# A change to a kernel

A Trainium2 kernel in raw Bass. Each change is traced through the code before it is run; then its result is given, and at the end why.

## The inputs

From the reference program:

~~~python
kernel_name = 'mk_flamingo_gated_d1_seqx_r8_0d9f3b'
~~~

The reference program's inputs, by name, type and shape:

~~~text
x: float32 [16, 64, 256]
ctx_2048: float32 [16, 64, 256]
g_xattn: float32 [1]
g_ffn: float32 [1]
L0_xattn_wq: float32 [256, 2048]
L0_xattn_wk: float32 [256, 512]
L0_xattn_wv: float32 [256, 512]
L0_xattn_wo: float32 [2048, 256]
L0_xattn_wk_ctx: float32 [256, 512]
L0_xattn_wv_ctx: float32 [256, 512]
L0_xattn_q_norm_w: float32 [128]
L0_xattn_k_norm_w: float32 [128]
L0_ffn_gate_w: float32 [256, 768]
L0_ffn_up_w: float32 [256, 768]
L0_ffn_down_w: float32 [768, 256]
L0_ffn_gate_scale: float32 [768]
L0_ffn_up_scale: float32 [768]
L0_ffn_down_scale: float32 [256]
~~~

## The kernel

This version passes the check below. Parts that the changes do not touch are left out, as marked.

~~~python
import math
from contextlib import ExitStack
import numpy as np
import concourse.bass as bass
from concourse import mybir
BATCHES, LEN, HID = 16, 64, 256
HEADS, GROUPS, DIM = 16, 4, 128
FF = 768
P = 128
TILES = BATCHES // 2
STEPS = TILES * GROUPS
HPG = HEADS // GROUPS
GW = HPG * DIM
KC = HID // P
FC = FF // P
HALF = DIM // 2
LN_EPS = 1e-5
RMS_EPS = 1e-6
MASKED = -1e30
FF_IN_SCALE = 64.0
E4M3_MIN_NORMAL = 2.0 ** -6
E4M3_ROUNDER = 1.5 * 2.0 ** 20
E4M3_OVERFLOW = 2.0 ** 120 / 460.0 * 256.0
EXPONENT_BITS = 0x7F800000
C_COS, C_SIN, C_MASK, C_ID, C_ALL = 0, DIM, 2 * DIM, 2 * DIM + LEN, 2 * DIM + LEN + P
S_KW, S_GATES, S_GATE, S_UP, S_ALL = 0, 1, 3, 3 + FC, 3 + 2 * FC
KV_KINDS = ("k_ctx", "k_self", "v_ctx", "v_self")
CHUNKS = [("kv", 0), ("kv", 1), ("q", 0), ("kv", 2), ("kv", 3), ("q", 1), ("q", 2), ("q", 3),
          ("gate", 0), ("gate", 1), ("up", 0), ("up", 1),
          ("o", 0), ("o", 1), ("o", 2), ("o", 3), ("down", 0), ("down", 1)]
FF_CHUNKS = [c for c in CHUNKS if c[0] in ("gate", "up", "down")]
WIDE = 4
NATIVE_TILES = {"kv": (3, 3, 3, 3), "q": (2, 2, 2, 2), "o": (3, 3, 2, 2)}
SPLIT_AT = {5: [("q", 0)], 6: [("q", 1), ("kv", 0)], 8: [("q", 2), ("kv", 1)], 9: [("q", 3), ("kv", 2)], 10: [("kv", 3)],
            11: [("o", 2)], 12: [("o", 3)], 13: [("o", 0)], 14: [("o", 1)]}
HIGH_PART_AT = {3: ("q", 0), 4: ("q", 1), 5: ("kv", 0), 6: ("q", 2), 7: ("kv", 1), 8: ("q", 3), 9: ("kv", 2), 10: ("kv", 3),
                11: ("o", 2), 12: ("o", 3), 13: ("o", 0), 14: ("o", 1)}
SPLIT_ORDER = [c for at in sorted(SPLIT_AT) for c in SPLIT_AT[at]]
ROUND_AT = {0: 0, 1: 1, 2: 2, 3: 3, 4: 4, 7: 5}
NAN_AT = 4
TOKENS_SPLIT_FROM = min(NATIVE_TILES["kv"][1::2] + NATIVE_TILES["q"])
TOKENS_RAW_UNTIL = max(NATIVE_TILES["kv"][1::2] + NATIVE_TILES["q"])
CTX_SPLIT_FROM = min(NATIVE_TILES["kv"][0::2])
FF_LATE = {4 * t + 6 + n: (t, piece) for t in range(TILES) for n, piece in enumerate((0, 1, 2, None))}
ROTATE_FIRST = tuple(k for k in range(12, STEPS) if k % GROUPS in (3, 0))
SHORT_OF_VECTOR = (3, STEPS + 1)
SCALE_DOWN_AT = {STEPS - 2 - FC + c: c for c in range(FC)}
LAST_STEP = STEPS + 7
WARM_MATMULS, WARM_COLS, KEEP_WARM = 11, 384, 4
MASK_COPIED_FROM, MASK_COPIED_UNTIL = 12, STEPS - GROUPS
def native(kind, i, t):
    return t < NATIVE_TILES[kind][i]
def mask_copied(s):
    return MASK_COPIED_FROM <= s < MASK_COPIED_UNTIL
def native_output(s):
    return native("o", s % GROUPS, s // GROUPS)
def outputs_split(s):
    return sum(not native_output(i) for i in range(s + 1))
def outputs_raw(s):
    return sum(native_output(i) for i in range(s + 1))
def build(nc, x, ctx_in, wq, wk, wv, wo, wk_ctx, wv_ctx,
          gate_w, up_w, down_w, down_scale, norm_rows, columns, constants, out):
    f32, f32r, f16, bf16, u32 = (mybir.dt.float32, mybir.dt.float32r, mybir.dt.float16, mybir.dt.bfloat16,
                                 mybir.dt.uint32)
    ALU, ACT, AX = mybir.AluOpType, mybir.ActivationFunctionType, mybir.AxisListType
    with ExitStack() as stack:
        def sb(name, shape, dt=f32):
            return stack.enter_context(nc.sbuf_tensor(name, shape, dt))
        def bank(name):
            return stack.enter_context(nc.psum_tensor(name, [P, 512], f32))
        def sem(name):
            return stack.enter_context(nc.semaphore(name))
        const = sb("const", [P, C_ALL])
        mask = sb("mask", [P, LEN], bf16)
        ident_bf = sb("ident_bf", [P, P], bf16)
        mask_all = sb("mask_all", [P, P])
        ident = const[:, C_ID:C_ID + P]
        minus_half = sb("minus_half", [P, HPG])
        rope = sb("rope", [P, 4, DIM])
# ... lines 80 to 85 left out
        down_rows = sb("down_rows", [P, HID])
        x_sb = sb("x_sb", [P, TILES, HID])
        ctx_t = sb("ctx_t", [P, 2, KC, P])
        xn = sb("xn", [P, HID])
        stage = sb("stage", [P, len(FF_CHUNKS), FF])
        with nc.sbuf_tensor("kv_raw", [P, 4, KC, GW], f32) as kv_raw, \
                nc.sbuf_tensor("q_raw", [P, GROUPS, KC, GW], f32) as q_raw, \
                nc.sbuf_tensor("o_raw", [P, GROUPS, HPG, HID], f32) as o_raw:
            raw = {"kv": kv_raw, "q": q_raw, "o": o_raw}
        kv_lo = sb("kv_lo", [P, 4, KC, GW], f32r)
        q_lo = sb("q_lo", [P, GROUPS, KC, GW], f32r)
# ... lines 97 to 99 left out
        w_o = (sb("o_hi", [P, GROUPS, HPG, HID], f32r), o_lo)
        split = {"kv": w_kv, "q": w_q, "o": w_o}
        w_ff = sb("w_ff", [P, 2, KC, FF], f16)
        w_down = sb("w_down", [P, FC, HID], f32r)
# ... lines 104 to 106 left out
        ff_bad = sb("ff_bad", [P, WIDE], bf16)
        ones_bf = sb("ones_bf", [P, WARM_COLS], bf16)
        xt = [sb(f"xt_{a}", [P, 2, 2 * KC, P], f32r) for a in ("hi", "lo")]
        xt_raw = sb("xt_raw", [P, 2, KC, P])
# ... lines 111 to 113 left out
        q_sin = sb("q_sin", [P, HPG, DIM])
        qt = sb("qt", [P, 2, HPG, LEN])
        k_cos = sb("k_cos", [P, HPG, DIM])
        k_sin = sb("k_sin", [P, HPG, DIM])
# ... lines 118 to 150 left out
        ps_t, ps_q, ps_s, ps_o, ps_f, ps_k, ps_y, ps_p = (
            bank(n) for n in ("ps_transposed", "ps_q", "ps_scores", "ps_attn", "ps_ff", "ps_kv", "ps_y", "ps_probs"))
        UP_BANK = (ps_o, ps_p, ps_y)
        ident_in, const_in, rows_in, small_in, down_rows_in, x0_in, x1_in, x_in = (
            sem(n) for n in ("ident_in", "const_in", "rows_in", "small_in", "down_rows_in", "x0_in", "x1_in", "x_in"))
        ctx_in_sem = [sem(f"ctx_in_{i}") for i in range(2)]
# ... lines 157 to 159 left out
        mask_cleared, mask_filled, mask_set = sem("mask_cleared"), sem("mask_filled"), sem("mask_set")
# ... lines 161 to 187 left out
        q_made, q_squared, q_cos_ready, q_sin_ready, q_rot_ready, ssq_moved, q_scale_ready, q_turned, qt_ready = (
            sem(n) for n in ("q_made", "q_squared", "q_cos_ready", "q_sin_ready", "q_rot_ready", "ssq_moved",
                             "q_scale_ready", "q_turned", "qt_ready"))
        scores_made, max_ready, bias_ready, exp_ready, inv_ready, probs_ready, probs_turned, pt_ready = (
            sem(n) for n in ("scores_made", "max_ready", "bias_ready", "exp_ready", "inv_ready", "probs_ready",
                             "probs_turned", "pt_ready"))
        attn_made, ot_raw_ready, ot_hi_ready, ot_lo_ready, y_made = (
            sem(n) for n in ("attn_made", "ot_raw_ready", "ot_hi_ready", "ot_lo_ready", "y_made"))
        def step(u, k):
            return u * (2 * GROUPS) + k
        def tile(u, m):
            return u * 2 + m
        def is_step(u, k):
            return not isinstance(u, int) or 0 <= step(u, k) < STEPS
        def is_tile(u, m):
            return not isinstance(u, int) or 0 <= tile(u, m) < TILES
        def run_steps(eng, one_step):
            for k in range(LAST_STEP):
                one_step(0, k)
        def at_step(u, k):
            return step(u, k) if isinstance(u, int) else None
        def kv_bank(u, m, j):
            return (ps_k, ps_f, ps_o, ps_p)[j] if first_tile(u, m) else ps_k
        def ff_bank(u, m, piece):
            if tile(u, m) == TILES - 2 and piece == 2:
                return ps_q
            return {0: ps_f, 1: ps_k, 2: ps_s, None: ps_q}[piece] if last_tile(u, m) else ps_f
        def projects_late(u, k):
            return isinstance(u, int) and (step(u, k) < 2 * GROUPS or step(u, k) >= STEPS - GROUPS)
        def tanh_part(u, m, piece):
            if last_tile(u, m) and piece:
                return probs[:, 2 * piece - 2:2 * piece, :]
            return tanh_g[:, :, :]
        def fuse_part(u, m, piece):
            if last_tile(u, m) and piece:
                return k_cos[:, 2 * piece - 2:2 * piece, :]
            return fuse[:, :, :]
        def first_tile(u, m):
            return isinstance(u, int) and tile(u, m) == 0
        def last_tile(u, m):
            return isinstance(u, int) and tile(u, m) == TILES - 1
        def four(ap):
            return ap[:, :].rearrange("p (h d) -> p h d", h=4)
        def rotated(ap):
            return ap.rearrange("p h (f j) -> p h f j", f=2)[:, :, ::-1, :]
        def halves(ap):
            return ap.rearrange("p h (f j) -> p h f j", f=2)
        def over_heads(row):
            return row.unsqueeze(1).broadcast_to([P, HPG, DIM])
        def staged(n):
            return stage[:, FF_CHUNKS.index(CHUNKS[n]), :]
        def raw_chunk(kind, i):
            return raw[kind][:, i].rearrange("p c n -> p (c n)")
        def tokens_split(t):
            return t - TOKENS_SPLIT_FROM + 1
        def context_split(t):
            return t - CTX_SPLIT_FROM + 1
        def x_tile(u, m):
            return x_sb[:, tile(u, m), :]
        block = stack.enter_context(nc.Block())
        @block.sync
        def _(sp):
            x_rows = x.rearrange("(t p) n -> p t n", p=P)
            out_rows = out.rearrange("(t p) n -> p t n", p=P)
            ctx_cols = ctx_in.rearrange("p (t n) -> p t n", t=TILES)
            kv_parts = [wk_ctx, wk, wv_ctx, wv]
            ff_parts = {"gate": gate_w, "up": up_w, "down": down_w}
            def load_chunk(n):
                kind, i = CHUNKS[n]
                if kind == "kv":
                    sp.dma_start(raw_chunk(kind, i), kv_parts[i]).then_inc(chunk_in[n], 16)
                elif kind == "q":
                    sp.dma_start(raw_chunk(kind, i), wq[i]).then_inc(chunk_in[n], 16)
                elif kind == "o":
                    sp.dma_start(raw_chunk(kind, i), wo[i]).then_inc(chunk_in[n], 16)
                else:
                    sp.dma_start(staged(n), ff_parts[kind][i]).then_inc(chunk_in[n], 16)
            def load_context(t):
                if t >= 2:
                    if native("kv", 0, t - 2):
                        sp.wait_ge(kv_made["k_ctx"], t - 1)
                    if native("kv", 2, t - 2):
                        sp.wait_ge(kv_made["v_ctx"], t - 1)
                    if t - 2 >= CTX_SPLIT_FROM:
                        sp.wait_ge(ctx_lo_ready, context_split(t - 2))
                sp.dma_start(ctx_t[:, t % 2, :, :].rearrange("p c n -> p (c n)"), ctx_cols[:, t, :])\
                  .then_inc(ctx_in_sem[t % 2], 16)
            def store_tile(t):
                sp.wait_ge(result_ready, t + 1)
                sp.dma_start(out_rows[:, t, :], x_sb[:, t, :]).then_inc(out_done, 16)
            sp.dma_start(x_sb[:, 0, :], x_rows[:, 0, :]).then_inc(x0_in, 16)
            sp.dma_start(const[:, C_ID:C_ID + P], constants[:, C_ID:C_ID + P]).then_inc(ident_in, 16)
            load_context(0)
            for n in range(2):
                load_chunk(n)
            sp.dma_start(rope[:, :, :].rearrange("p a n -> p (a n)"),
                         norm_rows.rearrange("(a n) -> a n", a=1).broadcast_to([P, 4 * DIM])).then_inc(rows_in, 16)
            sp.dma_start(const[:, 0:C_ID], constants[:, 0:C_ID]).then_inc(const_in, 16)
            load_chunk(2)
            sp.dma_start(small[:, :], columns).then_inc(small_in, 16)
            for n in range(3, 5):
                load_chunk(n)
            sp.dma_start(x_sb[:, 1, :], x_rows[:, 1, :]).then_inc(x1_in, 16)
            load_context(1)
            for n in range(5, len(CHUNKS)):
                if n == CHUNKS.index(("o", 0)):
                    sp.dma_start(x_sb[:, 2:TILES, :], x_rows[:, 2:TILES, :]).then_inc(x_in, 16)
                load_chunk(n)
            sp.dma_start(down_rows[:, :], down_scale.rearrange("(a n) -> a n", a=1).broadcast_to([P, HID]))\
              .then_inc(down_rows_in, 16)
            for t in range(2, TILES):
                load_context(t)
                if t >= 4:
                    store_tile(t - 4)
            for t in range(TILES - 4, TILES):
                store_tile(t)
            sp.wait_ge(out_done, 16 * TILES)
        @block.tensor
        def _(pe):
            def high_passes(dst, lhs, rhs):
                for i in range(KC):
                    for b in range(2):
                        nc.tensor.matmul(dst, lhs(0, i), rhs(b, i), start=(i == 0 and b == 0), stop=False)
            def low_passes(dst, lhs, rhs):
                for i in range(KC):
                    last = nc.tensor.matmul(dst, lhs(1, i), rhs(0, i), start=False, stop=(i == KC - 1))
                return last
            def one_pass(dst, lhs, weights):
                for i in range(KC):
                    last = nc.tensor.matmul(dst, lhs(i), weights[:, i, :], start=(i == 0), stop=(i == KC - 1))
                return last
            def weights_ready(kind, i, t):
                if t == 0:
                    pe.wait_ge(chunk_in[CHUNKS.index((kind, i))], 16)
                if t == NATIVE_TILES[kind][i]:
                    pe.wait_ge(w_lo_ready, SPLIT_ORDER.index((kind, i)) + 1)
            def turn(dst, srcs):
                for i, src in enumerate(srcs):
                    last = nc.tensor.matmul(dst[:, i * P:(i + 1) * P], src, ident, start=True, stop=True,
                                            is_transpose=True)
                return last
# ... lines 329 to 346 left out
            def output_low(u, k):
                if is_step(u, k - 2) and not native_output(k - 2):
                    s0, g0 = k - 2, (k - 2) % GROUPS
                    pe.wait_ge(ot_lo_ready, outputs_split(s0))
                    for h in range(HPG):
                        last = nc.tensor.matmul(ps_y[:, 0:HID], ot_lo[:, h, :], w_o[0][:, g0, h, :], start=False,
                                                stop=(g0 == GROUPS - 1 and h == HPG - 1))
                    last.then_inc(y_made, 1)
            def output_projection(u, k):
                output_high(u, k)
                output_low(u, k)
            def turn_context_keys(u, k):
                m, j = divmod(k, GROUPS)
                if j == 1 and is_tile(u, m + 1):
                    pe.wait_ge(kc_ready, tile(u, m + 1) + 1)
                    turn(ps_t, [kn[:, h, :] for h in range(GROUPS)]).then_inc(kc_turned, 1)
            def warm_up():
                pe.wait_ge(ones_set, 1)
                for i in range(WARM_MATMULS):
                    nc.tensor.matmul(ps_y[:, 0:WARM_COLS], ones_bf[:, 0:P], ones_bf[:, :], start=(i == 0),
                                     stop=(i == WARM_MATMULS - 1))
            def first_projections():
                pe.wait_ge(xn_ready, 1)
                pe.wait_ge(ident_in, 16)
                turn(ps_t, [xn[:, i * P:(i + 1) * P] for i in range(KC)]).then_inc(xc_turned, 1)
                for i in range(KEEP_WARM):
                    nc.tensor.matmul(ps_y[:, 0:2 * P], ones_bf[:, 0:P], ones_bf[:, 0:2 * P], start=(i == 0),
# ... lines 374 to 378 left out
                pe.wait_ge(kc_ready, 1)
                turn(ps_t, [kn_first[:, h, :] for h in range(GROUPS)]).then_inc(kc_turned, 1)
                keys_values(0, -2)
                pe.wait_ge(ks_ready, 1)
                pe.wait_ge(kc_stored, 1)
                turn(ps_t, [kn[:, h, :] for h in range(GROUPS)]).then_inc(ks_turned, 1)
                pe.wait_ge(q_rot_ready, 1)
                turn(ps_y, [q_rot[:, h, :] for h in range(HPG)]).then_inc(q_turned, 1)
                pe.wait_ge(q_squared, 1)
                weights_ready("q", 1, 0)
                one_pass(ps_q[:, :], lambda i: xt_raw[:, 0, i, :], q_raw[:, 1]).then_inc(q_made, 1)
            def spread_nan(u, k):
                if at_step(u, k) == NAN_AT:
                    pe.wait_ge(bad_ready, 1)
                    pe.wait_ge(ones_set, 1)
                    for i in range(WIDE):
                        last = nc.tensor.matmul(ps_f[:, 0:1], ones_bf[:, 0:P], ff_bad[:, i:i + 1], start=(i == 0),
                                                stop=(i == WIDE - 1))
                    last.then_inc(nan_spread, 1)
            def feed_last(piece, bank_f):
                def pass_of(w, bank, a):
                    for i in range(2):
                        for kc in range(KC):
                            c = 2 * piece + i
                            last = nc.tensor.matmul(bank[:, i * P:(i + 1) * P], w_ff[:, w, kc, c * P:(c + 1) * P],
                                                    x2t[a][:, (TILES - 1) % 2, kc, :], start=(a == 0 and i == 0 and kc == 0),
                                                    stop=(a == 1 and kc == KC - 1), skip_group_check=True)
                    return last
                pass_of(0, bank_f, 0)
                pass_of(1, UP_BANK[piece], 0)
                pe.wait_ge(x2_lo_ready, TILES)
                pass_of(0, bank_f, 1).then_inc(gate_made, 1)
                pass_of(1, UP_BANK[piece], 1).then_inc(ff_made, 1)
# ... lines 412 to 459 left out
            def keys_values(u, k):
                m, j = divmod(k, GROUPS)
                par, nxt = m % 2, (m + 1) % 2
                if is_tile(u, m + 1):
# ... lines 464 to 469 left out
                    elif is_native:
                        pe.wait_ge(ctx_in_sem[nxt], 16 * (t1 // 2 + 1))
                    elif kind.endswith("self"):
                        pe.wait_ge(xt_hi_ready, tokens_split(t1))
# ... lines 474 to 486 left out
                    if is_native:
                        tokens = ctx_t if kind.endswith("ctx") else xt_raw
                        one_pass(kv_bank(u, m + 1, j)[:, :], lambda i: tokens[:, nxt, i, :], kv_raw[:, j])\
                            .then_inc(kv_made[kind], 1)
# ... lines 491 to 499 left out
            def one_step(u, k):
                m, j = divmod(k, GROUPS)
                par, nxt = m % 2, (m + 1) % 2
                if is_step(u, k) and at_step(u, k) not in (0, STEPS - 1):
# ... lines 504 to 513 left out
                    if j == 0:
                        pe.wait_ge(ks_stored, tile(u, m) + 1)
                    turn(ps_t, [q_rot[:, h, :] for h in range(HPG)]).then_inc(q_turned, 1)
                if is_step(u, k + 1) and at_step(u, k) != 0:
                    g1 = (k + 1) % GROUPS
                    p1 = ((k + 1) // GROUPS) % 2
                    if is_step(u, k):
                        pe.wait_ge(q_sin_ready, step(u, k) + 1)
                        pe.wait_ge(q_squared, step(u, k) + 1)
                    q_tile = tile(u, (k + 1) // GROUPS)
                    is_native = native("q", g1, q_tile)
                    weights_ready("q", g1, q_tile)
                    if is_native:
                        pe.wait_ge(xt_raw_ready, q_tile + 1)
                        one_pass(ps_q[:, :], lambda i: xt_raw[:, p1, i, :], q_raw[:, g1]).then_inc(q_made, 1)
                    else:
                        tokens, weights = (lambda a, i: xt[a][:, p1, i, :]), (lambda b, i: w_q[b][:, g1, i, :])
                        pe.wait_ge(xt_hi_ready, tokens_split(q_tile))
                        high_passes(ps_q[:, :], tokens, weights)
                        pe.wait_ge(xt_lo_ready, tokens_split(q_tile))
                        low_passes(ps_q[:, :], tokens, weights).then_inc(q_made, 1)
                if not projects_late(u, k):
                    output_projection(u, k)
                if is_step(u, k):
                    pe.wait_ge(qt_ready, step(u, k) + 1)
                if j == 0 and is_tile(u, m + 1):
                    if at_step(u, k) == 0:
                        pe.wait_ge(ks_stored, 1)
                    pe.wait_ge(xn_ready, tile(u, m + 1) + 1)
                    turn(ps_t, [xn[:, i * P:(i + 1) * P] for i in range(KC)]).then_inc(xc_turned, 1)
                if j == 2 and is_tile(u, m - 1) and at_step(u, k) != STEPS - 2:
                    pe.wait_ge(x2_ready, tile(u, m - 1) + 1)
                    turn(ps_t, [x2n[:, i * P:(i + 1) * P] for i in range(KC)]).then_inc(x2_turned, 1)
                if j == 3 and is_tile(u, m + 1):
                    pe.wait_ge(ks_ready, tile(u, m + 1) + 1)
                    turn(ps_t, [kn[:, h, :] for h in range(GROUPS)]).then_inc(ks_turned, 1)
                if is_step(u, k):
                    if j == 0:
                        pe.wait_ge(ks_stored, tile(u, m) + 1)
                    if isinstance(u, int) and step(u, k) == 0:
                        pe.wait_ge(tables_ready, 6)
                    scores = four(ps_s)
                    if mask_copied(step(u, k)):
                        pe.wait_ge(mask_set, step(u, k) - MASK_COPIED_FROM + 1)
# ... lines 558 to 562 left out
                    for h in range(HPG):
                        for r in range(2):
                            last = nc.tensor.matmul(scores[r * LEN:(r + 1) * LEN, h, :], qt[:, r, h, :],
                                                    kt[:, par, j, 2 * r:2 * r + 2, :],
                                                    start=False, stop=(h == HPG - 1), skip_group_check=True)
                    last.then_inc(scores_made, 1)
                if at_step(u, k) == STEPS - 2:
                    pe.wait_ge(x2_ready, TILES - 1)
                    turn(ps_t, [x2n[:, i * P:(i + 1) * P] for i in range(KC)]).then_inc(x2_turned, 1)
                if at_step(u, k) == 0:
                    keys_values(0, -1)
# ... lines 574 to 584 left out
                if at_step(u, k) == STEPS - 2:
                    feed_forward(u, FF_LATE[k])
                    pe.wait_ge(q_rot_ready, STEPS)
                    pe.wait_ge(x2_lo_ready, TILES - 1)
                    turn(ps_t, [q_rot[:, h, :] for h in range(HPG)]).then_inc(q_turned, 1)
                spread_nan(u, k)
                if j in (0, 3) and at_step(u, k) != STEPS:
# ... lines 592 to 615 left out
        def _(act):
            def high_part(u, k):
                if at_step(u, k) in HIGH_PART_AT:
                    kind, i = HIGH_PART_AT[step(u, k)]
                    act.wait_ge(chunk_in[CHUNKS.index((kind, i))], 16)
                    nc.scalar.activation(split[kind][0][:, i].rearrange("p c n -> p (c n)"), raw_chunk(kind, i), ACT.Copy)\
                        .then_inc(w_hi_ready, 1)
            def convert_weights(i):
                kind, c = FF_CHUNKS[i]
                act.wait_ge(quant_ready, i + 1)
                nc.scalar.activation(w_ff[:, ("gate", "up").index(kind), c, :], staged(CHUNKS.index(FF_CHUNKS[i])),
                                     ACT.Copy).then_inc(quant_done, 1)
            def square_heads(src, dst):
                for h in range(HPG):
                    last = nc.scalar.activation(squares[:, h, :], src[:, h * DIM:(h + 1) * DIM], ACT.Square,
                                                accum_out=dst[:, h:h + 1])
                return last
            def fuse_high(u, slot):
                ff_m, piece = slot or (None, None)
                if piece is not None and not last_tile(u, ff_m):
                    act.wait_ge(fuse_ready, tile(u, ff_m) * 3 + piece + 1)
                    nc.scalar.activation(fuse_hi[:, 2 * piece:2 * piece + 2, :], fuse_part(u, ff_m, piece), ACT.Copy)\
                        .then_inc(fuse_hi_ready, 1)
            def copy_values(u, k):
                m, j = divmod(k, GROUPS)
                par, nxt = m % 2, (m + 1) % 2
                if j == 3 and is_tile(u, m + 1):
                    act.wait_ge(kv_made["v_ctx"], tile(u, m + 1) + 1)
                    for c in range(2):
                        last = nc.scalar.activation(values[c * LEN:(c + 1) * LEN, nxt, 1 - c, :],
                                                    kv_bank(u, m + 1, 2)[c * LEN:(c + 1) * LEN, :], ACT.Copy)
                    last.then_inc(vc_ready, 1)
                if j == 0 and is_tile(u, m):
                    act.wait_ge(kv_made["v_self"], tile(u, m) + 1)
                    for r in range(2):
                        last = nc.scalar.activation(values[r * LEN:(r + 1) * LEN, par, r, :],
                                                    kv_bank(u, m, 3)[r * LEN:(r + 1) * LEN, :], ACT.Copy)
                    last.then_inc(vs_ready, 1)
# ... lines 654 to 683 left out
            def one_step(u, k):
# ... lines 685 to 698 left out
                if is_step(u, k) and at_step(u, k) not in (0, STEPS - 1):
                    act.wait_ge(q_turned, step(u, k) + 1)
                    nc.scalar.activation(qt[:, :, :, :], ps_t[:, :].rearrange("p (h r l) -> p r h l", h=HPG, r=2),
                                         ACT.Copy).then_inc(qt_ready, 1)
                if is_step(u, k) and mask_copied(step(u, k)) and j == 2:
                    act.wait_ge(exp_ready, step(u, k))
                    act.wait_ge(mask_filled, 1)
                    nc.scalar.activation(four(ps_s), mask_all[:, :].unsqueeze(1).broadcast_to([P, HPG, P]), ACT.Copy)\
# ... lines 707 to 743 left out
                if j == 3 and is_tile(u, m + 1):
                    act.wait_ge(ks_turned, tile(u, m + 1) + 1)
                    nc.scalar.activation(kt[:, nxt, :, 0:4:3, :],
                                         ps_t[:, :].rearrange("p (g c m) -> p g c m", g=GROUPS, c=2), ACT.Copy)\
                        .then_inc(ks_stored, 1)
                if is_step(u, k - 1):
# ... lines 750 to 759 left out
                if j == 1 and is_tile(u, m + 1):
                    act.wait_ge(kc_turned, tile(u, m + 1) + 1)
                    nc.scalar.activation(kt[:, nxt, :, 2:0:-1, :],
                                         ps_t[:, :].rearrange("p (g c m) -> p g c m", g=GROUPS, c=2), ACT.Copy,
                                         scale=k_w_col).then_inc(kc_stored, 1)
                if is_step(u, k):
                    act.wait_ge(bias_ready, step(u, k) + 1)
                    for i in range(4):
                        last = nc.scalar.activation(probs[:, i, :], ps_s[:, i * P:(i + 1) * P], ACT.Exp,
                                                    bias=exp_bias[:, i:i + 1], scale=q_scale[:, k % 2, i:i + 1],
                                                    accum_out=row_sum[:, i:i + 1])
                    last.then_inc(exp_ready, 1)
                if at_step(u, k) == STEPS - 1:
                    fuse_high(u, FF_LATE[k - 1])
                if at_step(u, k) == 0:
                    copy_values(u, k)
                if j == 3 and is_tile(u, m + 2) and m + 2 >= CTX_SPLIT_FROM:
                    act.wait_ge(ctx_in_sem[par], 16 * ((m + 2) // 2 + 1))
                    if is_tile(u, m):
                        act.wait_ge(kv_made["v_ctx"], tile(u, m) + 1)
                    nc.scalar.activation(xt[0][:, par, KC:2 * KC, :], ctx_t[:, par, :, :], ACT.Copy)\
                        .then_inc(ctx_hi_ready, 1)
            def first_keys():
                act.wait_ge(xc_turned, 1)
                nc.scalar.activation(xt_raw[:, 0, :, :].rearrange("p c n -> p (c n)"), ps_t[:, 0:HID], ACT.Copy)\
                    .then_inc(xt_raw_ready, 1)
                act.wait_ge(kv_made["k_ctx"], 1)
                square_heads(kv_bank(0, 0, 0), k_ssq).then_inc(kc_squared, 1)
                act.wait_ge(kv_made["k_self"], 1)
                act.wait_ge(kc_squared, 1)
                act.wait_ge(kc_var_ready, 1)
                square_heads(kv_bank(0, 0, 1), k_ssq).then_inc(ks_squared, 1)
                act.wait_ge(small_in, 16)
                act.wait_ge(kc_turned, 1)
                nc.scalar.activation(kt[:, 0, :, 2:0:-1, :],
                                     ps_t[:, :].rearrange("p (g c m) -> p g c m", g=GROUPS, c=2), ACT.Copy,
                                     scale=k_w_col).then_inc(kc_stored, 1)
                nc.scalar.activation(tanh_gates[:, :], gates, ACT.Tanh).then_inc(gates_ready, 1)
                act.wait_ge(q_sin_ready, 1)
                act.wait_ge(ks_squared, 1)
                square_heads(ps_q, ssq).then_inc(q_squared, 1)
                act.wait_ge(ks_turned, 1)
                nc.scalar.activation(kt[:, 0, :, 0:4:3, :],
                                     ps_t[:, :].rearrange("p (g c m) -> p g c m", g=GROUPS, c=2), ACT.Copy)\
                    .then_inc(ks_stored, 1)
                act.wait_ge(q_turned, 1)
                nc.scalar.activation(qt[:, :, :, :], ps_y[:, :].rearrange("p (h r l) -> p r h l", h=HPG, r=2),
                                     ACT.Copy).then_inc(qt_ready, 1)
                copy_values(0, -1)
            first_keys()
            run_steps(act, one_step)
        @block.vector
        def _(dve):
            def as_f32(ap):
                return ap.bitcast(f32)
            def split_weights(u, k):
                for kind, i in SPLIT_AT.get(at_step(u, k), ()):
                    dve.wait_ge(w_hi_ready, SPLIT_ORDER.index((kind, i)) + 1)
                    tiles = NATIVE_TILES[kind][i]
                    if kind == "kv":
                        dve.wait_ge(kv_made[KV_KINDS[i]], tiles)
                    elif kind == "q":
                        dve.wait_ge(q_made, (tiles - 1) * GROUPS + i + 1)
                    else:
                        dve.wait_ge(y_made, (tiles - 1) * GROUPS + i + 1)
                    hi, lo = split[kind]
                    nc.vector.tensor_tensor(lo[:, i].rearrange("p c n -> p (c n)"), raw_chunk(kind, i),
                                            as_f32(hi[:, i].rearrange("p c n -> p (c n)")), ALU.subtract)\
# ... lines 828 to 842 left out
            def round_weights(i):
                n = CHUNKS.index(FF_CHUNKS[i])
                kind, c = FF_CHUNKS[i]
                dve.wait_ge(quant_sum, i + 1)
                nc.vector.tensor_tensor(staged(n), staged(n), quant_m[:, :], ALU.subtract)\
                    .then_inc(quant_diff if kind == "down" else quant_ready, 1)
# ... lines 849 to 863 left out
            def rope_table(n):
                dve.wait_ge(const_in, 16)
                dve.wait_ge(rows_in, 16)
                col = C_COS if n % 2 == 0 else C_SIN
                nc.vector.tensor_tensor(rope[:, n, :], const[:, col:col + DIM], rope[:, n, :], ALU.mult)\
                    .then_inc(tables_ready, 1)
            def mask_tables():
                nc.vector.tensor_copy(mask[:, :], const[:, C_MASK:C_MASK + LEN]).then_inc(tables_ready, 1)
                dve.wait_ge(ident_in, 16)
                nc.vector.tensor_copy(ident_bf[:, :], ident).then_inc(tables_ready, 1)
            def set_mask(s):
                if s == MASK_COPIED_FROM:
                    dve.wait_ge(mask_filled, 1)
                dve.wait_ge(exp_ready, s)
                nc.vector.tensor_copy(four(ps_s), mask_all[:, :].unsqueeze(1).broadcast_to([P, HPG, P])).then_inc(mask_set, 1)
            def scales():
                dve.wait_ge(small_in, 16)
                nc.vector.tensor_scalar(tanh_scale[:, :], small[:, S_GATE:S_GATE + FC], 0.5 / FF_IN_SCALE, None, ALU.mult)\
                    .then_inc(scales_ready, 1)
                nc.vector.scalar_tensor_tensor(fuse_scale[:, :], small[:, S_GATE:S_GATE + FC], 0.5 / FF_IN_SCALE ** 2,
                                               small[:, S_UP:S_UP + FC], ALU.mult, ALU.mult).then_inc(scales_ready, 1)
            def down_row_scale():
                dve.wait_ge(gates_ready, 1)
                dve.wait_ge(down_rows_in, 16)
                dve.wait_ge(nan_spread, 1)
                nc.vector.tensor_scalar(down_rows[:, :], down_rows[:, :], tanh_gates[:, 1:2], ps_f[:, 0:1],
                                        ALU.mult, ALU.add).then_inc(scales_ready, 1)
            def scale_down_weights(c):
                if c == 0:
                    dve.wait_ge(quant_done, WIDE + 2)
                    dve.wait_ge(scales_ready, 3)
                nc.vector.scalar_tensor_tensor(w_last[:, c, :], w_down[:, c, :].bitcast(f32), fuse_scale[:, c:c + 1],
                                               down_rows[:, :], ALU.mult, ALU.mult).then_inc(down_weighted, 1)
            def rotate_queries(u, k):
                m, j = divmod(k, GROUPS)
                par, nxt = m % 2, (m + 1) % 2
                if is_step(u, k + 1):
# ... lines 901 to 904 left out
                    if is_step(u, k):
                        dve.wait_ge(q_turned, step(u, k) + 1)
                    nc.vector.tensor_tensor(q_rot[:, :, :], four(ps_q), over_heads(rope[:, 0, :]), ALU.mult)\
                        .then_inc(q_cos_ready, 1)
# ... lines 909 to 945 left out
                    if last_tile(u, ff_m):
                        nc.vector.tensor_tensor(x_tile(u, ff_m), ff_bank(u, ff_m, piece)[:, 0:HID], x_tile(u, ff_m), ALU.add)\
                            .then_inc(result_ready, 1)
                        return
                    nc.vector.tensor_tensor(down_y, ff_bank(u, ff_m, piece)[:, 0:HID], down_rows[:, :], ALU.mult)\
                        .then_inc(down_scaled, 1)
            def attention_low(u, k):
                if is_step(u, k - 2) and not native_output(step(u, k - 2)):
                    dve.wait_ge(ot_hi_ready, outputs_split(step(u, k - 2)))
                    if k - 2 == STEPS - 1:
                        dve.wait_ge(y_made, STEPS - 1)
                    nc.vector.tensor_tensor(ot_lo[:, :, :].rearrange("p h (r l) -> p r h l", r=2),
                                            ps_o[:, :].rearrange("p (r h l) -> p r h l", r=2, h=HPG),
                                            as_f32(ot_hi[:, :, :]).rearrange("p h (r l) -> p r h l", r=2), ALU.subtract)\
                        .then_inc(ot_lo_ready, 1)
            def one_step(u, k):
                m, j = divmod(k, GROUPS)
                par, nxt = m % 2, (m + 1) % 2
                if at_step(u, k) == STEPS - 1:
                    dve.wait_ge(q_turned, STEPS)
                    nc.vector.tensor_copy(qt[:, :, :, :], ps_t[:, :].rearrange("p (h r l) -> p r h l", h=HPG, r=2))\
                        .then_inc(qt_ready, 1)
                if at_step(u, k) not in SHORT_OF_VECTOR:
                    attention_low(u, k)
                if j == 2 and is_tile(u, m - 1) and at_step(u, k) != GROUPS + 2:
                    dve.wait_ge(x2_inv_ready, tile(u, m - 1) + 1)
                    if is_tile(u, m + 1):
                        dve.wait_ge(xc_turned, tile(u, m + 1) + 1)
                    nc.vector.tensor_scalar(x2n[:, :], x_tile(u, m - 1), x2_mean[:, 0:1], x2_inv[:, 0:1],
                                            ALU.subtract, ALU.mult).then_inc(x2_ready, 1)
                if is_step(u, k) and mask_copied(step(u, k)) and j != 2:
                    set_mask(step(u, k))
                if at_step(u, k) in ROTATE_FIRST:
                    rotate_queries(u, k)
                if j == 3 and is_tile(u, m + 2) and at_step(u, k) != 3:
                    dve.wait_ge(ln_inv_ready, tile(u, m + 2) + 1)
                    if is_tile(u, m + 1):
                        dve.wait_ge(xc_turned, tile(u, m + 1) + 1)
                    if is_tile(u, m - 1):
                        dve.wait_ge(x2_turned, tile(u, m - 1) + 1)
# ... lines 986 to 1013 left out
                if j == 2 and is_tile(u, m - 1):
                    dve.wait_ge(x2_hi_ready, tile(u, m - 1) + 1)
                    nc.vector.tensor_tensor(x2t[1][:, (m - 1) % 2, :, :].rearrange("p c n -> p (c n)"), ps_t[:, 0:HID],
                                            x2t[0][:, (m - 1) % 2, :, :].rearrange("p c n -> p (c n)"),
                                            ALU.subtract).then_inc(x2_lo_ready, 1)
# ... lines 1019 to 1031 left out
                if j == 0 and is_tile(u, m + 1) and tile(u, m + 1) >= TOKENS_SPLIT_FROM:
                    dve.wait_ge(xt_hi_ready, tokens_split(tile(u, m + 1)))
                    nc.vector.tensor_tensor(xt[1][:, nxt, 0:KC, :].rearrange("p c n -> p (c n)"), ps_t[:, 0:HID],
                                            as_f32(xt[0][:, nxt, 0:KC, :].rearrange("p c n -> p (c n)")), ALU.subtract)\
                        .then_inc(xt_lo_ready, 1)
# ... lines 1037 to 1074 left out
                    nc.vector.tensor_scalar(ln_var[:, :], ln_mean[:, 1:2], LN_EPS, None, ALU.add).then_inc(ln_var_ready, 1)
                if j == 1 and is_tile(u, m - 1):
                    nc.vector.bn_aggr(x2_mean[:, :], x2_stats[:, :]).then_inc(x2_averaged, 1)
                    dve.wait_ge(x2_averaged, count)
                    if is_tile(u, m - 2):
                        dve.wait_ge(x2_inv_ready, count - 1)
                    nc.vector.tensor_scalar(x2_var[:, :], x2_mean[:, 1:2], LN_EPS, FF_IN_SCALE ** -2, ALU.add, ALU.mult)\
                        .then_inc(x2_var_ready, 1)
                split_weights(u, k)
                if at_step(u, k) in SCALE_DOWN_AT:
                    scale_down_weights(SCALE_DOWN_AT[step(u, k)])
                if at_step(u, k) in ROUND_AT:
                    rounding_constant(ROUND_AT[step(u, k)])
                if at_step(u, k) == GROUPS + 1:
                    dve.wait_ge(x2_inv_ready, 1)
                    dve.wait_ge(xc_turned, 2)
                    nc.vector.tensor_scalar(x2n[:, :], x_tile(u, m - 1), x2_mean[:, 0:1], x2_inv[:, 0:1],
                                            ALU.subtract, ALU.mult).then_inc(x2_ready, 1)
                if is_step(u, k):
                    dve.wait_ge(exp_ready, step(u, k) + 1)
                    nc.vector.reciprocal(row_inv[:, :], row_sum[:, :]).then_inc(inv_ready, 1)
                if at_step(u, k) == NAN_AT + 1:
                    down_row_scale()
                if j == 3 and is_tile(u, m + 2) and m + 2 >= CTX_SPLIT_FROM:
                    dve.wait_ge(ctx_hi_ready, context_split(m + 2))
                    nc.vector.tensor_tensor(xt[1][:, par, KC:2 * KC, :], ctx_t[:, par, :, :],
                                            as_f32(xt[0][:, par, KC:2 * KC, :]), ALU.subtract).then_inc(ctx_lo_ready, 1)
                if at_step(u, k) in ROUND_AT:
                    round_weights(ROUND_AT[step(u, k)])
                if at_step(u, k) in ROUND_AT and at_step(u, k) != 0:
                    out_of_range(ROUND_AT[step(u, k)])
            def normalize(t):
                dve.wait_ge(x0_in if t == 0 else x1_in, 16)
                nc.vector.bn_stats(ln_stats[:, :], x_sb[:, t, :]).then_inc(ln_counted, 1)
                dve.wait_ge(ln_counted, t + 1)
                nc.vector.bn_aggr(ln_mean[:, :], ln_stats[:, :]).then_inc(ln_averaged, 1)
                dve.wait_ge(ln_averaged, t + 1)
# ... lines 1112 to 1154 left out
        def _(pool):
            def inverse_root(dst, src):
                return nc.gpsimd.tensor_tensor(dst, src, minus_half[:, 0:src.shape[1]], ALU.pow)
# ... lines 1158 to 1171 left out
            def add_rotated(u, k):
                if is_step(u, k + 1):
                    pool.wait_ge(q_sin_ready, step(u, k + 1) + 1)
                    nc.gpsimd.tensor_tensor(q_rot[:, :, :], q_rot[:, :, :], q_sin[:, :, :], ALU.add)\
                        .then_inc(q_rot_ready, 1)
            def quantize_store(i):
                kind, c = FF_CHUNKS[i]
                pool.wait_ge(quant_nan, c + 1)
                nc.gpsimd.tensor_tensor(w_down[:, c * (FC // 2):(c + 1) * (FC // 2), :].rearrange("p c n -> p (c n)"),
                                        staged(CHUNKS.index(FF_CHUNKS[i])), quant_m[:, :], ALU.add)\
                    .then_inc(quant_done, 1)
            def one_step(u, k):
                m, j = divmod(k, GROUPS)
                if j == 1 and is_tile(u, m + 1):
                    t1 = tile(u, m + 1)
                    pool.wait_ge(kc_var_ready, t1 + 1)
                    if is_tile(u, m):
                        pool.wait_ge(ks_ready, t1)
                    inverse_root(k_inv[:, :], k_var[:, :]).then_inc(kc_inv_ready, 1)
                if at_step(u, k) in ROTATE_FIRST:
                    add_rotated(u, k)
                if at_step(u, k) != STEPS - 1:
                    fuse_rest(u, FF_LATE.get(k - 1))
                if j == 2 and is_tile(u, m + 1):
                    t1 = tile(u, m + 1)
                    pool.wait_ge(ks_roped, t1 + 1)
                    nc.gpsimd.tensor_tensor(k_cos[:, :, :], k_cos[:, :, :], k_sin[:, :, :], ALU.add)\
                        .then_inc(ks_added, 1)
                if at_step(u, k) not in ROTATE_FIRST:
                    add_rotated(u, k)
                if ROUND_AT.get(k - 1, 0) >= WIDE:
                    quantize_store(ROUND_AT[k - 1])
                if j == 2 and is_tile(u, m + 1):
                    t1 = tile(u, m + 1)
                    pool.wait_ge(ks_var_ready, t1 + 1)
                    pool.wait_ge(kc_ready, t1 + 1)
                    inverse_root(k_inv[:, :], k_var[:, :]).then_inc(ks_inv_ready, 1)
                    pool.wait_ge(ks_added, t1 + 1)
                    pool.wait_ge(ks_inv_ready, t1 + 1)
                    nc.gpsimd.tensor_tensor(kn[:, :, :], k_cos[:, :, :],
                                            k_inv[:, :].unsqueeze(2).broadcast_to([P, HPG, DIM]), ALU.mult)\
                        .then_inc(ks_ready, 1)
                if is_step(u, k + 1):
                    pool.wait_ge(ssq_moved, step(u, k + 1) + 1)
                    if is_step(u, k - 1):
                        pool.wait_ge(exp_ready, step(u, k - 1) + 1)
                    inverse_root(q_scale[:, (k + 1) % 2, :], ssq_eps[:, :]).then_inc(q_scale_ready, 1)
                if j == 2 and is_tile(u, m + 2) and at_step(u, k) != 2:
                    pool.wait_ge(ln_var_ready, tile(u, m + 2) + 1)
                    if is_tile(u, m + 1):
                        pool.wait_ge(xn_ready, tile(u, m + 1) + 1)
                    inverse_root(ln_inv[:, :], ln_var[:, :]).then_inc(ln_inv_ready, 1)
                if j == 1 and is_tile(u, m - 1):
                    pool.wait_ge(x2_var_ready, tile(u, m - 1) + 1)
                    if is_tile(u, m - 2):
                        pool.wait_ge(x2_ready, tile(u, m - 2) + 1)
                    inverse_root(x2_inv[:, :], x2_var[:, :]).then_inc(x2_inv_ready, 1)
                if is_step(u, k):
                    pool.wait_ge(inv_ready, step(u, k) + 1)
                    nc.gpsimd.tensor_tensor(probs[:, :, :], probs[:, :, :],
                                            row_inv[:, :].unsqueeze(2).broadcast_to([P, 4, P]), ALU.mult).then_inc(probs_ready, 1)
                if at_step(u, k) == STEPS - 1:
                    fuse_rest(u, FF_LATE[k - 1])
                if at_step(u, k) == 2:
                    pool.wait_ge(ln_var_ready, tile(u, m + 2) + 1)
                    if is_tile(u, m + 1):
                        pool.wait_ge(xn_ready, tile(u, m + 1) + 1)
                    inverse_root(ln_inv[:, :], ln_var[:, :]).then_inc(ln_inv_ready, 1)
            def fill_mask():
                nc.gpsimd.memset(mask_all[:, :], 0.0).then_inc(mask_cleared, 1)
                pool.wait_ge(mask_cleared, 1)
                pool.wait_ge(const_in, 16)
                for r in range(2):
                    rows = slice(r * LEN, (r + 1) * LEN)
                    last = nc.gpsimd.tensor_copy(mask_all[rows, rows], const[rows, C_MASK:C_MASK + LEN])
                last.then_inc(mask_filled, 1)
                pool.wait_ge(mask_filled, 1)
# ... lines 1249 to 1269 left out
_INS = ["x", "ctx", "wq", "wk", "wv", "wo", "wk_ctx", "wv_ctx", "gate_w", "up_w", "down_w", "down_scale",
# ... lines 1271 to 1274 left out
    def by_partition(w):
        return w.reshape(KC, P, GW).transpose(1, 0, 2).reshape(P, KC * GW)
    def swapped(w):
        return np.concatenate([w[HALF:], w[:HALF]])
# ... lines 1279 to 1298 left out
def shape_constants():
    inv_freq = (1.0 / 10000.0 ** (np.arange(0, DIM, 2, dtype=np.float32) / DIM)).astype(np.float32)
    angles = np.outer(np.arange(LEN, dtype=np.float32), inv_freq)
    angles = np.concatenate([angles, angles], -1)
    sign = np.where(np.arange(DIM) < HALF, -1.0, 1.0).astype(np.float32)
    table = np.zeros((P, C_ALL), np.float32)
    table[:, C_COS:C_COS + DIM] = np.tile(np.cos(angles), (2, 1))
    table[:, C_SIN:C_SIN + DIM] = np.tile(np.sin(angles) * sign, (2, 1))
    late = np.arange(LEN)[None, :] > np.arange(LEN)[:, None]
    table[:, C_MASK:C_MASK + LEN] = np.tile(np.where(late, MASKED, 0.0), (2, 1))
    table[:, C_ID:C_ID + P] = np.eye(P)
    return table
def kernel(**inputs):
# ... lines 1312 to 1316 left out
    for name, a in ((name, np.ascontiguousarray(given[name])) for name in _INS):
        arrays[f"in_{name}_dram"] = a
        args.append(nc.dram_tensor(f"in_{name}_dram", a.shape, mybir.dt.from_np(a.dtype), kind="ExternalInput").ap())
    args.append(nc.dram_tensor("out_0_dram", (TILES * P, HID), mybir.dt.float32, kind="ExternalOutput").ap())
# ... lines 1321 to 1325 left out
~~~

## The check

Each version is built for the chip and then run in the instruction-level simulator with its race detector on. The run must end, and the outputs must be finite and agree with the reference within bounds. A version can fail by a data race, a semaphore race, a deadlock, NaN or inf, wrong values, a read of memory that it has not written, or a refusal by the build. The simulator fills memory that was never written with NaN and refuses most reads of bytes that still belong to an earlier tile.

## Change 1, to the kernel above

~~~diff
--- before.py
+++ after.py
@@ -31,7 +31,7 @@
 FF_CHUNKS = [c for c in CHUNKS if c[0] in ("gate", "up", "down")]
 WIDE = 4
 NATIVE_TILES = {"kv": (3, 3, 3, 3), "q": (2, 2, 2, 2), "o": (3, 3, 2, 2)}
-SPLIT_AT = {5: [("q", 0)], 6: [("q", 1), ("kv", 0)], 8: [("q", 2), ("kv", 1)], 9: [("q", 3), ("kv", 2)], 10: [("kv", 3)],
+SPLIT_AT = {5: [("q", 0)], 6: [("q", 1), ("kv", 0), ("q", 2)], 8: [("kv", 1)], 9: [("q", 3), ("kv", 2)], 10: [("kv", 3)],
             11: [("o", 2)], 12: [("o", 3)], 13: [("o", 0)], 14: [("o", 1)]}
 HIGH_PART_AT = {3: ("q", 0), 4: ("q", 1), 5: ("kv", 0), 6: ("q", 2), 7: ("kv", 1), 8: ("q", 3), 9: ("kv", 2), 10: ("kv", 3),
                 11: ("o", 2), 12: ("o", 3), 13: ("o", 0), 14: ("o", 1)}
@@ -46,7 +46,7 @@
 SHORT_OF_VECTOR = (3, STEPS + 1)
 SCALE_DOWN_AT = {STEPS - 2 - FC + c: c for c in range(FC)}
 LAST_STEP = STEPS + 7
-WARM_MATMULS, WARM_COLS, KEEP_WARM = 11, 384, 4
+WARM_MATMULS, WARM_COLS, KEEP_WARM = 12, 384, 2
 MASK_COPIED_FROM, MASK_COPIED_UNTIL = 12, STEPS - GROUPS
 def native(kind, i, t):
     return t < NATIVE_TILES[kind][i]
@@ -276,8 +276,6 @@
                 sp.wait_ge(result_ready, t + 1)
                 sp.dma_start(out_rows[:, t, :], x_sb[:, t, :]).then_inc(out_done, 16)
             sp.dma_start(x_sb[:, 0, :], x_rows[:, 0, :]).then_inc(x0_in, 16)
-            sp.dma_start(const[:, C_ID:C_ID + P], constants[:, C_ID:C_ID + P]).then_inc(ident_in, 16)
-            load_context(0)
             for n in range(2):
                 load_chunk(n)
             sp.dma_start(rope[:, :, :].rearrange("p a n -> p (a n)"),
@@ -806,6 +804,9 @@
                 nc.scalar.activation(qt[:, :, :, :], ps_y[:, :].rearrange("p (h r l) -> p r h l", h=HPG, r=2),
                                      ACT.Copy).then_inc(qt_ready, 1)
                 copy_values(0, -1)
+            act.dma_start(const[:, C_ID:C_ID + P], constants[:, C_ID:C_ID + P]).then_inc(ident_in, 16)
+            act.dma_start(ctx_t[:, 0, :, :].rearrange("p c n -> p (c n)"),
+                          ctx_in.rearrange("p (t n) -> p t n", t=TILES)[:, 0, :]).then_inc(ctx_in_sem[0], 16)
             first_keys()
             run_steps(act, one_step)
         @block.vector
@@ -961,10 +962,6 @@
             def one_step(u, k):
                 m, j = divmod(k, GROUPS)
                 par, nxt = m % 2, (m + 1) % 2
-                if at_step(u, k) == STEPS - 1:
-                    dve.wait_ge(q_turned, STEPS)
-                    nc.vector.tensor_copy(qt[:, :, :, :], ps_t[:, :].rearrange("p (h r l) -> p r h l", h=HPG, r=2))\
-                        .then_inc(qt_ready, 1)
                 if at_step(u, k) not in SHORT_OF_VECTOR:
                     attention_low(u, k)
                 if j == 2 and is_tile(u, m - 1) and at_step(u, k) != GROUPS + 2:
@@ -1090,6 +1087,10 @@
                     dve.wait_ge(xc_turned, 2)
                     nc.vector.tensor_scalar(x2n[:, :], x_tile(u, m - 1), x2_mean[:, 0:1], x2_inv[:, 0:1],
                                             ALU.subtract, ALU.mult).then_inc(x2_ready, 1)
+                if at_step(u, k) == STEPS - 2:
+                    dve.wait_ge(q_turned, STEPS)
+                    nc.vector.tensor_copy(qt[:, :, :, :], ps_t[:, :].rearrange("p (h r l) -> p r h l", h=HPG, r=2))\
+                        .then_inc(qt_ready, 1)
                 if is_step(u, k):
                     dve.wait_ge(exp_ready, step(u, k) + 1)
                     nc.vector.reciprocal(row_inv[:, :], row_sum[:, :]).then_inc(inv_ready, 1)
~~~

### Trace

1. The hunks in order.
 - `SPLIT_AT`: `("q", 2)` moves from step 8 to step 6. Touches raw, hi and lo of q 2, `w_hi_ready`, `w_lo_ready`, `q_made`.
 - `WARM_MATMULS` 11 to 12, `KEEP_WARM` 4 to 2. Touches `ps_y`, `ones_bf`.
 - SP loses the identity load and `load_context(0)`.
 - ACT gains both before `first_keys()`: `const` identity columns, `ctx_t[:, 0]`, `ident_in`, `ctx_in_sem[0]`.
 - DVE's last `qt` copy moves from the head of step 31 to step 30, before `reciprocal`. Touches `ps_t`, `qt`, `q_turned`, `qt_ready`.

2. Does the split order change? Sorted steps give q0; q1, kv0, q2; kv1; q3, kv2; kv3; then o2, o3, o0, o1. The old list flattens identically, so q2 remains index 3 and PE still waits `w_lo_ready` 4 at its first split use. High parts go q0, q1, kv0, q2 at steps 3 to 6, so `w_hi_ready` 4 names q2.

3. Is q 2's raw data still needed at step 6? `q_lo` appears after the `with` that held the raw buffers, so each lo slice takes its raw slice's bytes: 4 x 2 x 512 x 4 = 16384 bytes per partition for both kv and q. The split waits `q_made >= (2-1)*4+2+1 = 7`. PE makes number 7 (projection for step 6) at k=5. The next q 2 projection is step 10, issued at k=9, using split weights. The count guards the last native read, and `w_hi_ready` 4 guards the other raw reader.

4. Could step 6 now lock? DVE waits for ACT's high part of the same step. After `exp` in ACT's `one_step` no `high_part` is printed and no lines are omitted there, so the call lies before it, in omitted lines. What DVE still owes in step 6 after `split_weights` is the reciprocal, `inv_ready` 7, which itself waits `exp_ready` 7. ACT's exp does not wait on that. Steps 10 to 14 already pair high part and split in one step, with the same function positions. No printed cycle.

5. Warm-up: i runs 0..11 with start at 0 and stop at 11; width 384 fits one 512-column bank. The keep-warm loop runs i=0,1; its stop expression is omitted. It writes 256 columns and carries no useful data; later `turn(ps_y, ...)` starts afresh. No printed semaphore counts these matmuls.

6. ACT DMAs: per the Trainium skill's DMA page, ACT is a legal HWDGE issuer, and these are plain f32 copies. Destinations are SBUF. PE waits `ident_in` 16 before the first `turn`, and `mask_tables` waits it too. The two remaining SP loads into `const` and `rope` touch other columns or tensors. No ACT wait precedes the new DMAs, so nothing can hold them back.

7. Can two queues' increments meet on `ctx_in_sem[0]`? ACT posts 0 to 16 for tile 0. SP's tile 2 load first waits `kv_made["k_ctx"] >= 1` and `kv_made["v_ctx"] >= 1`. PE's printed `wait_ge(ctx_in_sem[nxt], 16 * (t1 // 2 + 1))` belongs to native projections. The v_ctx projection supplies the printed chain: 16 arrived, projection done, then SP posts toward 32. The same chain orders the two writes of `ctx_t[:, 0]`. Closed without relying on queue order.

8. Moved `qt` copy: can DVE reach it before PE supplies `q_turned` 32? PE step 30 runs scores(30), turns `x2n`, runs `feed_forward` for (6, 0), waits `q_rot_ready` 32 and `x2_lo_ready` 7, then turns. DVE issues `x2_lo_ready` 7 earlier in step 30. Step 30 is outside `ROTATE_FIRST`; its rotation call lies in omitted lines, but none are omitted after `split_weights`, so it precedes the copy. Pool's `add_rotated` at 30 precedes its wait for `inv_ready` 31.

9. Only `reciprocal(30)` and its consumers are newly behind the wait. They feed probabilities of step 30, while the printed ACT `is_step(u, k - 1)` structure consumes the previous step's. PE lines 574 to 584 and `feed_forward` are omitted; the printed lines show no need for `inv_ready` 31 before the turn. `SCALE_DOWN_AT` ends at 29.

10. Data hazards of the copy: scores(30) read `qt` before the turn, and PE matmuls complete in program order per the Trainium skill's TensorE page, so `q_turned` 32 covers them. PE waited `qt_ready` 31 before those scores, hence ACT's increment precedes DVE's to 32. The ACT and DVE reads of `ps_t` for `x2t` finished before `x2_lo_ready` 7. PE at step 31 waits `qt_ready` 32 before its scores. The removed wait at 31 is now earlier in the same DVE stream.

11. The riskiest access is the early `qt` write and its blocking wait; `q_turned >= STEPS` closes the memory hazard, and the position of `inv_ready` 31 leaves no visible cycle. The remaining risk is a deadlock through omitted PE lines. Forecast: it passes.

Verdict before the run: it passes the check (chance of passing: 85 in 100).

### Result

The version failed with a data race.

~~~text
PsumBankConflict: PSUM bank conflict (core 0): PE WRITE(ps_scores) and the earlier Activation READ(ps_scores) both use PSUM bank 2, partitions 0-31, and nothing orders them: the earlier instruction is Activation instruction #552 and engine PE is only synchronized with Activation instructions through #548.
Prior Instruction I-3431 : ACT Activation out=[dt.float32@probs_set+384:[[512, 128], [1, 128]], dt.float32@row_sum_set+3:[[4, 128], [1, 1]]] in=[dt.float32@ps_scores_set+384:[[512, 128], [1, 128]], dt.float32@exp_bias_set+3:[[4, 128], [1, 1]], dt.float32@q_scale_set+3:[[8, 128], [1, 1]], 0] func=ActivationFunctionType.Exp  update:S[exp_ready]++1
Current Instruction I-2326 :  PE Matmult wait:S[qt_ready]>=32 out=[dt.float32@ps_scores_set:[[512, 64], [128, 4], [1, 64]]] in=[dt.bfloat16@mask_set:[[64, 128], [0, 4], [1, 64]], dt.bfloat16@ident_bf_set:[[128, 128], [1, 64]]] start_tensor_calc=True stop_tensor_calc=False tile_size=(128, 64) tile_position=(0, 0) 
  Fi
~~~

## Trying a fix

The message, cut after its instruction lines, sets a PE `Matmult` that waits `qt_ready` 32, the mask write opening step 31's scores, against Activation #552. That `Exp` reads `ps_scores_set+384` with `q_scale_set+3`: i=3 of an even step, hence step 30. PE knows Activation only through #548.
At steps 1 to 30 ACT copies `qt` after the previous step's `Exp`, so `qt_ready` also frees `ps_s`. At step 31 DVE copies. Before the change, DVE's `wait_ge(exp_ready, 31)` for step 30's `reciprocal` preceded that copy. The moved block under `STEPS - 2` raises `qt_ready` to 32 ahead of that wait.
A repair must order `exp_ready` 31 before PE's write. Waiting on PE keeps the early copy; waiting on DVE before it would hold it back.

~~~diff
--- before.py
+++ after.py
@@ -551,4 +551,6 @@
                     if isinstance(u, int) and step(u, k) == 0:
                         pe.wait_ge(tables_ready, 6)
+                    if at_step(u, k) == STEPS - 1:
+                        pe.wait_ge(exp_ready, STEPS - 1)
                     scores = four(ps_s)
                     if mask_copied(step(u, k)):
~~~

The count is right: step 30's last `Exp` is increment 31, and all four run in order on ACT. Increment 32 needs step 31's scores, so it comes after this wait and cannot race with it. No new cycle is expected, since the old `qt_ready` 32 already depended on `exp_ready` 31. The remaining risk is another ordering that the moved copy carried into left-out lines; the printed lines show only this one. Chance of passing: 90 in 100.

The patched version passed the check.

The pass confirms that `exp_ready` 31 is the missing order and that no deadlock follows. The patch cures the fault and keeps the early `qt` copy; PE's wait stands only at step 31. The chain behind "Increment 32 needs step 31's scores" runs through left-out lines. The other hunks passed only together, so none is proven alone, and the patched version was not run on a chip.

## Why change 1 failed

The deciding rule is in the Trainium skill's PSUM page: a TensorE write and a ScalarE read of one bank and quadrant must be ordered. On a chip an overlap raises `PSUM_COLLISION` and can corrupt the scores read (not run).

The trace in hindsight. Step 9 left the first gap. It said "Only `reciprocal(30)` and its consumers are newly behind the wait" which holds on the printed lines, but tells only what the move delays. It never asked what the copy no longer follows, namely `dve.wait_ge(exp_ready, step(u, k) + 1)`.

Step 10 then covered `qt` and `ps_t`, and took "PE at step 31 waits `qt_ready` 32 before its scores" as sufficient. It did not test `ps_s`, the bank those scores overwrite. Step 11 repeated this by saying that `q_turned >= STEPS` closes the memory hazard. It then named a deadlock as the remaining risk, where the run met a race.

The printed code was enough to raise this hazard, though some PE lines between the two steps are omitted. ACT reads `ps_s[:, i * P:(i + 1) * P]` in the exp, PE writes `scores = four(ps_s)` one step later, and `mask_copied(31)` is false because the range stops at 28, so `mask_set` gives no order. PE's printed waits between the step 30 and step 31 scores contain no `exp_ready`; the patched version adds it. The counts in steps 2, 3 and 7 hold on a recount.

To carry over. When an instruction that increments a semaphore is moved ahead of another wait on its engine, list every buffer that the semaphore's waiter goes on to use, and check whether the wait left behind was what ordered earlier conflicting accesses to that buffer.
